# A change to a kernel

A Trainium2 kernel in raw Bass. Each change is traced through the code before it is run; then its result is given, and at the end why.

## The inputs

The reference program's inputs, by name, type and shape:

~~~text
x: float32 [100000, 64]
src: int32 [25000]
dst: int32 [25000]
edge_attr_64: float32 [25000, 64]
L0_gnn_W1: float32 [64, 64]
L0_gnn_b1: float32 [64]
L0_gnn_W2: float32 [64, 64]
L0_gnn_b2: float32 [64]
L1_gnn_W1: float32 [64, 64]
L1_gnn_b1: float32 [64]
L1_gnn_gamma1: float32 [64]
L1_gnn_beta1: float32 [64]
L1_gnn_W2: float32 [64, 64]
L1_gnn_b2: float32 [64]
L1_gnn_gamma2: float32 [64]
L1_gnn_beta2: float32 [64]
L1_gnn_W3: float32 [64, 64]
L1_gnn_b3: float32 [64]
L1_gnn_gamma3: float32 [64]
L1_gnn_beta3: float32 [64]
~~~

## The kernel

This version passes the check below. Parts that the changes do not touch are left out, as marked.

~~~python
import concourse.bass as bass
from concourse import mybir
from contextlib import ExitStack
F32 = mybir.dt.float32
F16 = mybir.dt.float16
I32 = mybir.dt.int32
ACT = mybir.ActivationFunctionType
ALU = mybir.AluOpType
AX = mybir.AxisListType
P = 128
N, E, F = 100000, 25000, 64
HYPER = 3125
EPS = 1e-5
G = 16
CHUNK = P * G
NC = -(-N // CHUNK)
# ... lines 17 to 23 stand in the diff
DUMMY = NP
TILES = -(-E // P)
LANES = 7
STEPS = TILES // LANES
# ... lines 28 to 33 stand in the diff
ROWS2 = TILES - P
# ... lines 35 to 38 left out
HW = F + 1
def node_chunks(table, rows=NP):
    return table[0:rows, :].rearrange("(c p g) f -> c p (g f)", p=P, g=G)
def window_of(i, b):
    return i * (SLOTS // DEPTH) + b // DEPTH
def chunk_of(view, c):
    return view[bass.ds(c, 1), :, :].rearrange("a p n -> (a p) n")
class Net:
    def __init__(self, nc, ctx, args):
        self.nc, self.args = nc, args
        def sb(name, shape, dt=F32):
            return ctx.enter_context(nc.sbuf_tensor(name, shape, dt))
        def dram(name, shape, dt=F32):
            return nc.dram_tensor(name, shape, dt, kind="Internal").ap()
        self.x_copied = ctx.enter_context(nc.semaphore("x_copied"))
        self.zeroed = ctx.enter_context(nc.semaphore("zeroed"))
        self.passed = ctx.enter_context(nc.semaphore("passed"))
# ... lines 56 to 61 stand in the diff
        self.hyper1 = dram("hyper1_rows", (HROWS, HW))
        self.hyper2 = dram("hyper2_rows", (HROWS, HW))
        self.src_padded = dram("src_padded", (TILES, P), I32)
        self.dst_padded = dram("dst_padded", (TILES, P), I32)
        self.same_dst = dram("same_dst", (TILES, P, P))
        self.summed = dram("summed_rows", (STEPS, P, LANES * F))
# ... lines 68 to 70 left out
        self.src_idx = sb("src_idx", [P, TILES], I32)
# ... lines 72 to 76 left out
        self.dinv = sb("dinv", [P, COLS])
        self.far_share = sb("far_share", [P, COLS])
        self.ident = sb("ident", [P, P])
        self.before = sb("before", [P, P])
# ... lines 81 to 86 stand in the diff
        self.gcn_b = sb("gcn_b", [P, 3])
# ... lines 88 to 91 left out
def wait_alone(engine, sem, value, net):
    engine.wait_ge(sem, value)
    engine.sem_inc(net.passed, 1)
class Chain:
    def __init__(self, engine, sem, base=0):
        self.engine, self.sem, self.base, self.n = engine, sem, base, 0
    def __call__(self, instruction):
        self.n += 1
        instruction.then_inc(self.sem, 1)
        self.engine.wait_ge(self.sem, self.base + self.n)
def load_tables(net):
    nc, a = net.nc, net.args
    with ExitStack() as ctx:
        def sb(name, shape, dt=F32):
            return ctx.enter_context(nc.sbuf_tensor(f"load_{name}", shape, dt))
# ... lines 107 to 109 left out
        rows = {n: sb(f"{n}_rows", [P, 2, P], I32) for n in names}
# ... lines 111 to 128 left out
        padded, edges_in, rows_ready, cols_ready = sem("padded"), sem("edges_in"), sem("rows_ready"), sem("cols_ready")
        consts_ready, zero_ready = sem("consts_ready"), sem("zero_ready")
        weights_in, padded_out = sem("weights_in"), sem("padded_out")
        flags_ready, flags_out, dve_step, pool_step = sem("flags_ready"), sem("flags_out"), sem("dve_step"), sem("pool_step")
        with nc.Block() as block:
# ... lines 134 to 173 left out
            def _(pool):
                for name in names:
                    nc.gpsimd.memset(rows[name][:, :, :], PAD_NODE).then_inc(padded, 1)
                for w in net.gcn_w:
# ... lines 178 to 183 stand in the diff
                                        base=0, pattern=[[-1, P]], channel_multiplier=1).then_inc(consts_ready, 1)
# ... lines 185 to 201 left out
            def _(dve):
                step = Chain(dve, dve_step)
# ... lines 204 to 210 stand in the diff
                step(nc.vector.tensor_reduce(last_tile[:, 1:2], worse[:, :], AX.X, ALU.max))
# ... lines 212 to 229 left out
                step(nc.vector.tensor_tensor(reaches[:, :, :], chunk_end[:, :].rearrange("o (c a) -> o c a", a=1).broadcast_to([1, NC, WINDOWS]),
                                             lowest_all[:, :].rearrange("o (a m) -> o a m", a=1).broadcast_to([1, NC, WINDOWS]), ALU.is_gt))
                step(nc.vector.tensor_tensor(reaches[:, :, :], reaches[:, :, :], window_no[:, :, :], ALU.mult))
                step(nc.vector.tensor_reduce(n_windows[:, :], reaches[:, :, :], AX.X, ALU.max))
# ... lines 234 to 240 stand in the diff
                    nc.tensor.transpose(cols[name][:, P:TILES], rows_f[name][0:ROWS2, 1, :],
                                        net.ident[0:ROWS2, 0:ROWS2]).then_inc(cols_ready, 1)
# ... lines 243 to 247 left out
def count_nodes(net):
    nc = net.nc
    half = COLS // 2
    with ExitStack() as ctx:
        def sb(name, shape, dt=F32):
            return ctx.enter_context(nc.sbuf_tensor(f"count_{name}", shape, dt))
        def sem(name):
            return ctx.enter_context(nc.semaphore(f"count_{name}"))
# ... lines 256 to 264 left out
        same = [sb(f"same{i}", [P, LANES, P]) for i in range(2)]
# ... lines 266 to 276 left out
        light_hot, light_used, counted = sem("light_hot"), sem("light_used"), sem("counted")
# ... lines 278 to 280 left out
        dve_step, earlier_ready, earlier_used, degree_ready, root_ready = sem("dve_step"), sem("earlier_ready"), sem("earlier_used"), sem("degree_ready"), sem("root_ready")
        scalars_ready, scalars_out = sem("scalars_ready"), sem("scalars_out")
        dst_rows = net.dst_padded.rearrange("(i u) k -> i u k", u=LANES)
        same_dst = net.same_dst.rearrange("(i u) p k -> i p u k", u=LANES)
# ... lines 285 to 446 left out
        def sb(name, shape, dt=F32):
            return ctx.enter_context(nc.sbuf_tensor(f"h{stage}_{name}", shape, dt))
        src_i, to_i = sb("src_i", [P, LANES], I32), sb("to_i", [P, LANES], I32)
        got, work, scal = sb("got", [P, LANES, F]), sb("work", [P, LANES, F]), sb("scal", [P, LANES, 2])
        mean, scale = sb("mean", [P, LANES]), sb("scale", [P, LANES])
        msg, summed = sb("msg", [P, LANES, HW]), sb("summed", [P, LANES, HW])
        same = sb("same", [P, LANES, P])
        sums = ctx.enter_context(nc.psum_tensor(f"h{stage}_sums", [P, 512], F32))
        idx_ready, gathered, same_in, act_in, act_out, msg_ready, sums_ready, summed_ready, added = (sems[n][0] for n in
            ("h_idx_ready", "h_gathered", "h_same_in", "h_act_in", "h_act_out", "h_msg_ready", "h_sums_ready", "h_summed_ready", "h_added"))
        dve_step, scal_in = sems["h_dve_step"][stage], sems["h_scal_in"][0]
# ... lines 458 to 469 left out
            def _(sp):
                tiles = net.same_dst.rearrange("(i u) p k -> i p u k", u=LANES)
                loop, first = light_rounds(sp)
                with loop as i:
                    r = i + first
                    sp.wait_ge(sums_ready, r)
                    sp.dma_start(same[:, :, :], tiles[bass.ds(i, 1), :, :, :].rearrange("a p u k -> (a p) u k")).then_inc(same_in, 16)
# ... lines 477 to 526 left out
            def _(act):
                loop, first = light_rounds(act)
                with loop as i:
                    r = i + first
                    if stage == 0:
                        act.wait_ge(act_in, 2 * r + 1)
                        nc.scalar.activation(scale[:, :], scale[:, :], ACT.Sqrt, bias=net.eps[:, :], scale=1.0 / F).then_inc(act_out, 1)
                    act.wait_ge(act_in, 2 * r + 2)
                    nc.scalar.activation(msg[:, :, 0:F], work[:, :, :], ACT.Relu).then_inc(act_out, 1 + (stage == 1))
            @block.tensor
            def _(pe):
                loop, first = light_rounds(pe)
                with loop as i:
                    r = i + first
                    pe.wait_ge(msg_ready, r + 1)
                    pe.wait_ge(act_out, 2 * r + 2)
                    pe.wait_ge(same_in, 16 * r + 16)
                    for u in range(LANES):
                        last = nc.tensor.matmul(sums[:, u * HW:(u + 1) * HW], same[:, u, :], msg[:, u, :], start=True, stop=True)
                    last.then_inc(sums_ready, 1)
def hyperedges_to_nodes(net, stage, sems):
# ... lines 548 to 551 left out
    with ExitStack() as ctx:
        def sb(name, shape, dt=F32):
            return ctx.enter_context(nc.sbuf_tensor(f"n{stage}_{name}", shape, dt))
        from_i, src_i, to_i = (sb(n, [P, LANES], I32) for n in ("from_i", "src_i", "to_i"))
        src_row = sb("src_row", [P, LANES, P], I32)
        got, last_got, scal = sb("got", [P, LANES, HW]), sb("last_got", [P, HW]), sb("scal", [P, LANES, 2])
        inverse, mean, mean_t, summed = sb("inverse", [P, LANES]), sb("mean", [P, LANES, F]), sb("mean_t", [F, LANES * P]), sb("summed", [P, LANES * F])
        same, earlier = sb("same", [P, LANES, P]), sb("earlier", [P, LANES, P])
        n_earlier, row, dummy = sb("n_earlier", [P, LANES]), sb("row", [P, LANES]), sb("dummy", [P, 1])
        turned = ctx.enter_context(nc.psum_tensor(f"n{stage}_turned", [P, 1024], F32))
        product = ctx.enter_context(nc.psum_tensor(f"n{stage}_product", [P, 512], F32))
        last_in, idx_ready, to_ready, gathered, row_in, row_used = (sems[n][0] for n in
            ("n_last_in", "n_idx_ready", "n_to_ready", "n_gathered", "n_row_in", "n_row_used"))
        mean_ready, turned_ready, mean_t_ready, product_ready, summed_ready, added, scal_in = (sems[n][0] for n in
            ("n_mean_ready", "n_turned_ready", "n_mean_t_ready", "n_product_ready", "n_summed_ready", "n_added", "n_scal_in"))
        dve_step = sems["n_dve_step"][stage]
# ... lines 568 to 574 left out
        def over(t, width):
            return t.rearrange("p (u o) -> p u o", o=1).broadcast_to([P, LANES, width])
        with nc.Block() as block:
            @block.sync
            def _(sp):
                sp.dma_start(last_got[:, :], table[HYPER - 1:HYPER, :].broadcast_to([P, HW])).then_inc(last_in, 16)
                loop, first = light_rounds(sp)
                with loop as i:
                    r = i + first
                    sp.wait_ge(row_used, r)
                    sp.dma_start(src_row[:, :, :].rearrange("p u k -> p (u k)"),
                                 net.src_padded.rearrange("(s u) k -> s (u k)", u=LANES)[bass.ds(i, 1), :]
                                 .broadcast_to([P, LANES * P])).then_inc(row_in, 16)
# ... lines 588 to 650 left out
            def _(pe):
                def through_w(n, tiles, to_sum):
                    pe.wait_ge(mean_ready, n)
                    for u in range(tiles):
                        last = nc.tensor.matmul(turned[0:F, u * P:(u + 1) * P], mean[:, u, :], to_sum(u), start=True, stop=True)
                    last.then_inc(turned_ready, 1)
                    pe.wait_ge(mean_t_ready, n)
                    for u in range(tiles):
                        last = nc.tensor.matmul(product[:, u * F:(u + 1) * F], mean_t[:, u * P:(u + 1) * P],
                                                net.conv_w[stage][:, :], start=True, stop=True)
                    last.then_inc(product_ready, 1)
                loop, first = light_rounds(pe)
                through_w(first + (stage + 1), 1, lambda u: net.ident[:, :])
# ... lines 664 to 678 stand in the diff
        ticks(i, turn - 1)
    if spills:
# ... lines 681 to 684 left out
def wait_chunks(engine, sem, before, chunks):
    if not isinstance(chunks, int) or chunks > 0:
        engine.wait_ge(sem, chunks + before)
def slot_rounds(k):
    return NC // SLOTS + (k < NC % SLOTS)
def norm_nodes(net):
    nc = net.nc
    with ExitStack() as ctx:
        def sb(name, shape, dt=F32):
            return ctx.enter_context(nc.sbuf_tensor(f"ln_{name}", shape, dt))
        def sem(name):
            return ctx.enter_context(nc.semaphore(f"ln_{name}"))
# ... lines 697 to 702 left out
        mean, var, scale = ([sb(f"{n}{k}", [P, G]) for k in range(SLOTS)] for n in ("mean", "var", "scale"))
# ... lines 704 to 707 left out
        mean_ready, dev_ready, sq_ready, var_ready, root_ready, scale_ready, scaled_ready, h_ready = (
            sem(n) for n in ("mean_ready", "dev_ready", "sq_ready", "var_ready", "root_ready", "scale_ready", "scaled_ready", "h_ready"))
        dve_step, scale_step = sem("dve_step"), sem("scale_step")
        loaded, x_stored, y_stored = ([sem(f"{n}{k}") for k in range(SLOTS)] for n in ("loaded", "x_stored", "y_stored"))
        x1, y = node_chunks(net.x1), node_chunks(net.y)
# ... lines 713 to 728 left out
                def store(c, k, i, kept):
                    sp.wait_ge(x_ready, c + 1)
                    sp.dma_start(chunk_of(x1, c), flat(xt[k])).then_inc(x_stored[k], 16)
# ... lines 732 to 813 left out
def gather_edges(net, layer, sems):
    nc = net.nc
    with ExitStack() as ctx:
        def sb(name, shape, dt=F32):
            return ctx.enter_context(nc.sbuf_tensor(f"e{layer}_{name}", shape, dt))
        src_i = [sb(f"src_i{b}", [P, LANES], I32) for b in range(SLOTS)]
        same = [sb(f"same{b}", [P, LANES, P]) for b in range(SLOTS)]
        got = [sb(f"got{b}", [P, LANES, F]) for b in range(SLOTS)]
        summed = [sb(f"summed{b}", [P, LANES * F]) for b in range(SLOTS)]
        sums = [ctx.enter_context(nc.psum_tensor(f"e{layer}_sums{b}", [P, 512], F32)) for b in range(SLOTS)]
        src_ready, sums_ready, summed_ready, v_copied = (sems[n][0] for n in
            ("src_ready", "sums_ready", "summed_ready", "v_copied"))
        same_in, gathered, summed_out = sems["same_in"], sems["gathered"], sems["summed_out"]
        steps, rounds = layer * STEPS, layer * ROUNDS
        src_cols = net.src_idx[:, :].rearrange("p (m u q) -> p m u q", u=LANES, q=DEPTH)
        same_dst = net.same_dst.rearrange("(m u q) p k -> m q p u k", u=LANES, q=DEPTH)
        with nc.Block() as block:
# ... lines 831 to 847 left out
                def gather(b):
                    for u in range(LANES):
                        pool.indirect_dma_start(out=got[b][:, u, :], out_offset=None, in_=net.y[:, :],
                                                in_offset=bass.IndirectOffsetOnAxis(ap=src_i[b][:, u:u + 1], axis=0)
                                                ).then_inc(gathered[b], 16)
# ... lines 853 to 862 left out
                def take_src(i, b):
                    nc.vector.tensor_copy(src_i[b][:, :], src_cols[:, bass.ds(window_of(i, b), 1), :, b % DEPTH].rearrange("p a u -> p (a u)")
                                          ).then_inc(src_ready, 1)
# ... lines 866 to 878 left out
            def _(act):
                with act.Fori(0, ROUNDS) as i:
                    for b in range(SLOTS):
                        act.wait_ge(summed_ready, i * SLOTS + (steps + b + 1))
                        act.dma_start(chunk_of(net.summed, i * SLOTS + b), summed[b][:, :]).then_inc(summed_out[b], 16)
                for b in range(SLOTS):
                    act.wait_ge(summed_out[b], 16 * (rounds + ROUNDS))
            @block.tensor
            def _(pe):
                def sum_rows(b, i):
                    pe.wait_ge(same_in[b], 16 * (rounds + i) + 16)
                    pe.wait_ge(gathered[b], 16 * LANES * (rounds + i) + 16 * LANES)
                    for u in range(LANES):
                        last = nc.tensor.matmul(sums[b][:, u * F:(u + 1) * F], same[b][:, u, :], got[b][:, u, :],
                                                start=True, stop=True)
                    last.then_inc(sums_ready, 1)
                for b in range(SLOTS):
                    sum_rows(b, 0)
                with pe.Fori(1, ROUNDS) as i:
# ... lines 898 to 905 stand in the diff
        to_add = [sb(f"to_add{b}", [P, LANES, F]) for b in range(SLOTS)]
        dst_i = [sb(f"dst_i{b}", [P, LANES], I32) for b in range(SLOTS)]
# ... lines 908 to 926 stand in the diff
                def stage(i, b):
                    sp.dma_start(to_add[b][:, :, :].rearrange("p u f -> p (u f)"), chunk_of(net.summed, i * SLOTS + b)).then_inc(add_in[b], 16)
# ... lines 929 to 960 left out
            def _(dve):
                def scale(c, k, i, kept):
# ... lines 963 to 966 left out
                def count(c, k, i, kept):
                    for h in range(2):
                        dve.wait_ge(z_ready, 2 * c + (halves + h + 1))
                        unit = z_half(c, k, h, kept)
# ... lines 971 to 994 stand in the diff
                    wait_chunks(act, t_ready, halves, 2 * (c - (SLOTS - 1)))
                    n = act.value_load(net.windows[0:1, bass.ds(c, 1)], min_val=0, max_val=WINDOWS)
                    for u in range(LANES):
                        act.wait_ge(added[u], n * (16 * DEPTH) + 16 * steps)
                    act.dma_start(rows[k][:, :, :].rearrange("p g f -> p (g f)"), chunk_of(v, c)).then_inc(loaded[k], 16)
                def copy(c, k, i, kept):
                    wait_chunks(act, m_ready, halves, 2 * (c - 1))
# ... lines 1002 to 1035 stand in the diff
                                               op0=ALU.mult, op1=ALU.add).then_inc(moments_ready, 1)
                dve.wait_ge(mixed_ready, layer + 1)
# ... lines 1038 to 1040 left out
                dve.wait_ge(root_ready, layer + 1)
                step(nc.vector.reciprocal(root[:, :], root[:, :]))
                step(nc.vector.tensor_tensor(factor[:, :], root[:, :], net.gamma[:, layer:layer + 1], ALU.mult))
# ... lines 1044 to 1060 stand in the diff
        z_in = [sb(f"z_in{k}", [P, G * F]) for k in range(2)]
        normed = [sb(f"normed{k}", [P, G * F]) for k in range(2)]
# ... lines 1063 to 1089 stand in the diff
                chunk_ticks(act, (norm, 0))
# ... lines 1091 to 1097 stand in the diff
                    t.then_inc(t_ready, 1)
                chunk_ticks(pe, (turn, 0))
            @block.vector
            def _(dve):
# ... lines 1102 to 1124 stand in the diff
                        cut = TAIL_P // 16 * 16
                        pool.dma_start(tail[0:cut, :], flat[0:cut, :]).then_inc(stored[k], 16)
# ... lines 1127 to 1133 stand in the diff
        def sems(names, n):
            return {name: [ctx.enter_context(nc.semaphore(f"{name}{k}")) for k in range(n)] for name in names}
        with nc.sbuf_tensor("zero", [P, 2512], F32) as net.zero:
# ... lines 1137 to 1146 left out
        stats = ctx.enter_context(nc.sbuf_tensor("stats", [P, 2 * NC, 6], F32))
        factor = ctx.enter_context(nc.sbuf_tensor("factor", [P, 1], F32))
        offset = ctx.enter_context(nc.sbuf_tensor("offset", [P, 1], F32))
        edge_sems = sems(("src_ready", "sums_ready", "summed_ready", "v_copied"), 1) | sems(("same_in", "gathered", "summed_out"), SLOTS)
# ... lines 1151 to 1164 stand in the diff
    import numpy as np
# ... lines 1166 to 1176 left out
~~~

## The check

Each version is built for the chip and then run in the instruction-level simulator with its race detector on. The run must end, and the outputs must be finite and agree with the reference within bounds. A version can fail by a data race, a semaphore race, a deadlock, NaN or inf, wrong values, a read of memory that it has not written, or a refusal by the build. The simulator fills memory that was never written with NaN and refuses most reads of bytes that still belong to an earlier tile.

## Change 1, to the kernel above

~~~diff
--- before.py
+++ after.py
@@ -17,7 +17,9 @@
 NP = NC * CHUNK
 SLOTS = 4
 KEPT = 36
+KEPT_G = 28
 LOAD_LEAD = 2
+GW = F + 1
 SPILLED = (-(-(NC - KEPT) // 2), (NC - KEPT) // 2)
 TAIL_P = (N - (NC - 1) * CHUNK) // G
 COLS = NC * G
@@ -28,6 +30,7 @@
 ROUNDS = STEPS // SLOTS
 DEPTH = 2
 WINDOWS = STEPS // DEPTH
+TURN_CHUNKS = NC // ROUNDS
 REACH = DEPTH - 1
 EP = TILES * P
 PAD_NODE = NP - 1
@@ -56,6 +59,7 @@
         self.x1 = dram("x1_rows", (NP + P, F))
         self.conv = dram("conv_rows", (NP + P, F))
         self.y = dram("y_rows", (NP, F))
+        self.g = dram("g_rows", (NP, GW))
         self.v = dram("v_rows", (NP + LANES * P, F))
         self.z = dram("z_units", (NC, P, G // 2 * P))
         self.node_scalars = dram("node_scalars", (NP, 2))
@@ -81,6 +85,7 @@
         self.pair_mean = sb("pair_mean", [P, P])
         self.part = sb("part", [P, 1])
         self.eps = sb("eps", [P, 1])
+        self.ones = sb("ones", [F, P])
         self.conv_w = [sb(f"conv_w{i}", [F, F]) for i in range(2)]
         self.conv_b = [sb(f"conv_b{i}", [P, F]) for i in range(2)]
         self.gcn_w = [sb(f"gcn_w{i}", [P, P]) for i in range(3)]
@@ -178,6 +183,7 @@
                     nc.gpsimd.memset(w[:, :], 0.0).then_inc(zero_ready, 1)
                 nc.gpsimd.memset(zero[:, :], 0.0).then_inc(zero_ready, 1)
                 nc.gpsimd.memset(net.eps[:, :], EPS).then_inc(consts_ready, 1)
+                nc.gpsimd.memset(net.ones[:, :], 1.0).then_inc(consts_ready, 1)
                 step = Chain(pool, pool_step)
                 step(nc.gpsimd.memset(net.ident[:, :], 0.0))
                 nc.gpsimd.affine_select(out=net.ident[:, :], in_=net.ident[:, :], compare_op=ALU.not_equal, fill=1.0,
@@ -204,7 +210,7 @@
                 dve.wait_ge(edges_in, 144)
                 for name in names:
                     nc.vector.tensor_copy(rows_f[name][:, :, :], rows[name][:, :, :]).then_inc(rows_ready, 1)
-                dve.wait_ge(consts_ready, 7)
+                dve.wait_ge(consts_ready, 8)
                 dve.wait_ge(rows_ready, 3)
                 step(nc.vector.tensor_tensor(rows_f["next"][:, :, :], rows_f["dst"][:, :, :], rows_f["next"][:, :, :], ALU.is_gt))
                 step(nc.vector.tensor_reduce(worse[:, :], rows_f["next"][:, :, :], AX.X, ALU.max))
@@ -234,7 +240,7 @@
                 step(nc.vector.tensor_copy(net.windows[:, :], n_windows[:, :]))
             @block.tensor
             def _(pe):
-                pe.wait_ge(consts_ready, 7)
+                pe.wait_ge(consts_ready, 8)
                 pe.wait_ge(rows_ready, 3)
                 for name in ("src", "dst"):
                     nc.tensor.transpose(cols[name][:, 0:P], rows_f[name][:, 0, :], net.ident[:, :]).then_inc(cols_ready, 1)
@@ -664,15 +670,15 @@
                 with loop as i:
                     r = i + first
                     through_w(r + (stage + 2), LANES, lambda u: same[:, u, :])
-def chunk_ticks(engine, *stages, peeled=1, spills=True):
+def chunk_ticks(engine, *stages, peeled=1, spills=True, kept=KEPT):
     last_lag = max(lag for _, lag in stages)
-    turn = KEPT // SLOTS if spills else NC // SLOTS
+    turn = kept // SLOTS if spills else NC // SLOTS
     def ticks(i, at, k_range=range(SLOTS)):
         for k in k_range:
             for step, lag in stages:
                 n = SLOTS * at + k - lag
                 if 0 <= n < NC:
-                    step(SLOTS * i + (k - lag), n % SLOTS, i + (n // SLOTS - at), n < KEPT)
+                    step(SLOTS * i + (k - lag), n % SLOTS, i + (n // SLOTS - at), n < kept)
     for i in range(peeled):
         ticks(i, i)
     with engine.Fori(peeled, turn) as i:
@@ -898,8 +904,148 @@
                     for b in range(SLOTS):
                         pe.wait_ge(summed_ready, i * SLOTS + (steps + b + 1 - SLOTS))
                         sum_rows(b, i)
-def add_and_transform(net, layer, sems, stats, z_kept):
+def round_slots(q):
+    return len(range(q, TURN_CHUNKS, SLOTS))
+def normalise_and_gather(net, layer, sems, affine, g_kept):
     nc = net.nc
+    with ExitStack() as ctx:
+        def sb(name, shape, dt=F32):
+            return ctx.enter_context(nc.sbuf_tensor(f"g{layer}_{name}", shape, dt))
+        src_i = [sb(f"src_i{b}", [P, LANES], I32) for b in range(SLOTS)]
+        same = [sb(f"same{b}", [P, LANES, P]) for b in range(SLOTS)]
+        got = [sb(f"got{b}", [P, LANES, GW]) for b in range(SLOTS)]
+        summed = [sb(f"summed{b}", [P, LANES, F]) for b in range(SLOTS)]
+        edge_offset = sb("edge_offset", [P, LANES, F])
+        g_in = [sb(f"g_in{q}", [P, G, GW]) for q in range(SLOTS)]
+        v_out = [sb(f"v_out{q}", [P, G, F]) for q in range(SLOTS)]
+        node_offset = [sb(f"node_offset{q}", [P, G, F]) for q in range(2)]
+        sums = [ctx.enter_context(nc.psum_tensor(f"g{layer}_sums{b}", [P, 512], F32)) for b in range(SLOTS)]
+        src_ready, sums_ready, summed_ready, v_ready, norm_step = (sems[n][0] for n in
+            ("src_ready", "sums_ready", "summed_ready", "v_ready", "norm_step"))
+        same_in, gathered, summed_out, g_loaded, v_stored = (sems[n] for n in ("same_in", "gathered", "summed_out", "x_in", "stored"))
+        steps, rounds = layer * STEPS, layer * ROUNDS
+        past = layer - 1
+        src_cols = net.src_idx[:, :].rearrange("p (m u q) -> p m u q", u=LANES, q=DEPTH)
+        same_dst = net.same_dst.rearrange("(m u q) p k -> m q p u k", u=LANES, q=DEPTH)
+        v, g = node_chunks(net.v), node_chunks(net.g)
+        kept_rounds = KEPT_G // TURN_CHUNKS
+        steps_of_round = 2 * SLOTS + 2 * TURN_CHUNKS
+        factor_row, offset_row = affine[:, 0, :], affine[:, 1, :]
+        def over(t, n):
+            return t.rearrange("p (o f) -> p o f", o=1).broadcast_to([P, n, F])
+        def in_turn(edge_step, chunk):
+            for b in range(SLOTS):
+                edge_step(b)
+                for j in range(2 * b, min(2 * b + 2, TURN_CHUNKS)):
+                    chunk(j)
+        def by_rounds(engine, work):
+            work(0, True)
+            with engine.Fori(1, kept_rounds) as i:
+                work(i, True)
+            with engine.Fori(kept_rounds, ROUNDS - 1) as i:
+                work(i, False)
+            work(ROUNDS - 1, False)
+        with nc.Block() as block:
+            @block.sync
+            def _(sp):
+                def work(i, kept):
+                    def edge_step(b):
+                        if not isinstance(i, int) or i > 0:
+                            sp.wait_ge(sums_ready, i * SLOTS + (steps + b + 1 - SLOTS))
+                        sp.dma_start(same[b][:, :, :], same_dst[bass.ds(window_of(i, b), 1), b % DEPTH, :, :, :]
+                                     .rearrange("a p u k -> (a p) u k")).then_inc(same_in[b], 16)
+                    def chunk(j):
+                        if not kept:
+                            last = j - SLOTS if j >= SLOTS else (round_slots(j) - 1) * SLOTS + j - TURN_CHUNKS
+                            sp.wait_ge(v_ready, i * TURN_CHUNKS + (past * NC + last + 1))
+                            sp.dma_start(g_in[j % SLOTS][:, :, :].rearrange("p g f -> p (g f)"), chunk_of(g, i * TURN_CHUNKS + j)
+                                         ).then_inc(g_loaded[j % SLOTS], 16)
+                    in_turn(edge_step, chunk)
+                by_rounds(sp, work)
+            @block.gpsimd
+            def _(pool):
+                def gather(b):
+                    for u in range(LANES):
+                        pool.indirect_dma_start(out=got[b][:, u, :], out_offset=None, in_=net.g[:, :],
+                                                in_offset=bass.IndirectOffsetOnAxis(ap=src_i[b][:, u:u + 1], axis=0)
+                                                ).then_inc(gathered[b], 16)
+                for b in range(SLOTS):
+                    pool.wait_ge(src_ready, steps + b + 1)
+                    gather(b)
+                with pool.Fori(1, ROUNDS) as i:
+                    for b in range(SLOTS):
+                        pool.wait_ge(sums_ready, i * SLOTS + (steps + b + 1 - SLOTS))
+                        wait_alone(pool, src_ready, i * SLOTS + (steps + b + 1), net)
+                        gather(b)
+            @block.vector
+            def _(dve):
+                def take_src(i, b):
+                    nc.vector.tensor_copy(src_i[b][:, :], src_cols[:, bass.ds(window_of(i, b), 1), :, b % DEPTH].rearrange("p a u -> p (a u)")
+                                          ).then_inc(src_ready, 1)
+                def work(i, kept):
+                    step = Chain(dve, norm_step, (i + past * ROUNDS) * steps_of_round)
+                    def edge_step(b):
+                        dve.wait_ge(summed_out[b], 16 * (rounds + i))
+                        dve.wait_ge(sums_ready, i * SLOTS + (steps + b + 1))
+                        got_sums = sums[b][:, 0:LANES * GW].rearrange("p (u f) -> p u f", f=GW)
+                        step(nc.vector.tensor_tensor(summed[b][:, :, :], got_sums[:, :, 0:F], over(factor_row, LANES), ALU.mult))
+                        step(nc.vector.tensor_tensor(edge_offset[:, :, :], over(offset_row, LANES),
+                                                     got_sums[:, :, F:GW].broadcast_to([P, LANES, F]), ALU.mult))
+                        nc.vector.tensor_tensor(summed[b][:, :, :], summed[b][:, :, :], edge_offset[:, :, :], ALU.add).then_inc(summed_ready, 1)
+                        if not (isinstance(i, int) and i == ROUNDS - 1):
+                            take_src(i + 1, b)
+                    def chunk(j):
+                        c, q = i * TURN_CHUNKS + j, j % SLOTS
+                        if kept:
+                            rows = g_kept[:, bass.ds(c, 1), :, 0:F].rearrange("p a g f -> p (a g) f")
+                        else:
+                            dve.wait_ge(g_loaded[q], 16 * ((i - kept_rounds) * round_slots(q) + (past * (ROUNDS - kept_rounds) * round_slots(q) + j // SLOTS + 1)))
+                            rows = g_in[q][:, :, 0:F]
+                        dve.wait_ge(v_stored[q], 16 * (i * round_slots(q) + (past * ROUNDS * round_slots(q) + j // SLOTS)))
+                        step(nc.vector.tensor_tensor(v_out[q][:, :, :], rows, over(factor_row, G), ALU.mult))
+                        step(nc.vector.tensor_tensor(node_offset[j % 2][:, :, :], over(offset_row, G),
+                                                     net.dinv[:, bass.ds(c * G, G)].rearrange("p (g o) -> p g o", o=1).broadcast_to([P, G, F]), ALU.mult))
+                        nc.vector.tensor_tensor(v_out[q][:, :, :], v_out[q][:, :, :], node_offset[j % 2][:, :, :], ALU.add).then_inc(v_ready, 1)
+                    in_turn(edge_step, chunk)
+                    assert step.n == steps_of_round
+                for b in range(SLOTS):
+                    take_src(0, b)
+                by_rounds(dve, work)
+            @block.scalar
+            def _(act):
+                def work(i, kept):
+                    def edge_step(b):
+                        act.wait_ge(summed_ready, i * SLOTS + (steps + b + 1))
+                        act.dma_start(chunk_of(net.summed, i * SLOTS + b), summed[b][:, :, :].rearrange("p u f -> p (u f)")
+                                      ).then_inc(summed_out[b], 16)
+                    def chunk(j):
+                        act.wait_ge(v_ready, i * TURN_CHUNKS + (past * NC + j + 1))
+                        act.dma_start(chunk_of(v, i * TURN_CHUNKS + j), v_out[j % SLOTS][:, :, :].rearrange("p g f -> p (g f)")
+                                      ).then_inc(v_stored[j % SLOTS], 16)
+                    in_turn(edge_step, chunk)
+                by_rounds(act, work)
+                for b in range(SLOTS):
+                    act.wait_ge(summed_out[b], 16 * (rounds + ROUNDS))
+                    act.wait_ge(v_stored[b], 16 * ROUNDS * round_slots(b) * layer)
+            @block.tensor
+            def _(pe):
+                def sum_rows(b, i):
+                    pe.wait_ge(same_in[b], 16 * (rounds + i) + 16)
+                    pe.wait_ge(gathered[b], 16 * LANES * (rounds + i) + 16 * LANES)
+                    for u in range(LANES):
+                        last = nc.tensor.matmul(sums[b][:, u * GW:(u + 1) * GW], same[b][:, u, :], got[b][:, u, :],
+                                                start=True, stop=True)
+                    last.then_inc(sums_ready, 1)
+                for b in range(SLOTS):
+                    sum_rows(b, 0)
+                with pe.Fori(1, ROUNDS) as i:
+                    for b in range(SLOTS):
+                        pe.wait_ge(summed_ready, i * SLOTS + (steps + b + 1 - SLOTS))
+                        sum_rows(b, i)
+def add_and_transform(net, layer, sems, stats, out_kept):
+    nc = net.nc
+    final = layer == 2
+    n_kept = KEPT if final else KEPT_G
     with ExitStack() as ctx:
         def sb(name, shape, dt=F32):
             return ctx.enter_context(nc.sbuf_tensor(f"t{layer}_{name}", shape, dt))
@@ -908,19 +1054,28 @@
         rows = [sb(f"rows{k}", [P, G, F]) for k in range(SLOTS)]
         turned = [sb(f"turned{k}", [P, G * F]) for k in range(2)]
         z_out = [sb(f"z_out{k}", [P, G * F]) for k in range(2)]
-        t_ps = [ctx.enter_context(nc.psum_tensor(f"t{layer}_t_ps{k}", [P, G * F], F32)) for k in range(2)]
-        m_ps = [ctx.enter_context(nc.psum_tensor(f"t{layer}_m_ps{k}", [P, G * F], F32)) for k in range(2)]
+        t_ps = [ctx.enter_context(nc.psum_tensor(f"t{layer}_t_ps{h}", [P, 512], F32)) for h in range(2)]
+        m_ps = [ctx.enter_context(nc.psum_tensor(f"t{layer}_m_ps{h}", [P, 512], F32)) for h in range(2)]
+        if not final:
+            b_ps = [ctx.enter_context(nc.psum_tensor(f"t{layer}_b_ps{k}", [P, G * F], F32)) for k in range(2)]
+            g_out = [sb(f"g_out{k}", [P, G, GW]) for k in range(2)]
         dst_ready, scaled_ready, t_ready, turned_ready, m_ready, z_ready, counted = (sems[n][0] for n in
             ("dst_ready", "scaled_ready", "t_ready", "turned_ready", "m_ready", "z_ready", "counted"))
-        add_in, added, loaded, z_stored = sems["add_in"], sems["added"], sems["loaded"], sems["z_stored"]
-        v = node_chunks(net.v)
+        back_ready, g_ready = sems["b_t_ready"][0], sems["rows_ready"][0]
+        add_in, added, loaded, out_stored = sems["add_in"], sems["added"], sems["loaded"], sems["z_stored"]
+        v, g = node_chunks(net.v), node_chunks(net.g)
+        stored_before = [layer * (NC - NC // 2), layer * (NC // 2)]
         dst_cols = net.dst_idx[:, :].rearrange("p (m u q) -> p m u q", u=LANES, q=DEPTH)
         steps, rounds = layer * STEPS, layer * ROUNDS
         chunks, halves = layer * NC, 2 * layer * NC
         def z_half(c, k, h, kept):
+            if kept and final:
+                return out_kept[:, bass.ds(c * (G * F) + h * 512, 512)]
+            return z_out[k % 2][:, h * 512:(h + 1) * 512]
+        def g_rows(c, k, kept):
             if kept:
-                return z_kept[:, bass.ds(c * (G * F) + h * 512, 512)]
-            return z_out[k % 2][:, h * 512:(h + 1) * 512]
+                return out_kept[:, bass.ds(c, 1), :, :].rearrange("p a g f -> p (a g) f")
+            return g_out[k % 2][:, :, :]
         with nc.Block() as block:
             @block.sync
             def _(sp):
@@ -971,24 +1126,39 @@
                         if isinstance(c, int) and c == NC - 1:
                             unit = unit.rearrange("q (j p) -> q j p", p=P)[:, :, 0:TAIL_P]
                         nc.vector.bn_stats(stats[:, bass.ds(2 * c + h, 1), :].rearrange("p a s -> p (a s)"), unit).then_inc(counted, 1)
-                chunk_ticks(dve, (scale, 0), (count, 3))
+                def back_rows(c, k, i, kept):
+                    dve.wait_ge(back_ready, c + (chunks + 1))
+                    if not kept:
+                        dve.wait_ge(out_stored[k % 2], 16 * (2 * i + (k // 2 + stored_before[k % 2])))
+                    dinv = net.dinv[:, bass.ds(c * G, G)].rearrange("p (g o) -> p g o", o=1)
+                    nc.vector.tensor_tensor(g_rows(c, k, kept)[:, :, 0:F], b_ps[k % 2][:, :].rearrange("p (g f) -> p g f", g=G),
+                                            dinv.broadcast_to([P, G, F]), ALU.mult)
+                    nc.vector.tensor_scalar(g_rows(c, k, kept)[:, :, F:GW], dinv, 1.0, None, ALU.mult).then_inc(g_ready, 1)
+                chunk_ticks(dve, (scale, 0), (count, 3), *([] if final else [(back_rows, 3)]), kept=n_kept)
             @block.tensor
             def _(pe):
                 def turn(c, k, i, kept):
                     pe.wait_ge(scaled_ready, c + (chunks + 1))
-                    wait_chunks(pe, turned_ready, halves, 2 * (c - 1))
                     for j in range(G // 2):
-                        t = nc.tensor.transpose(t_ps[k % 2][:, j * P:(j + 1) * P],
+                        if j % 4 == 0:
+                            wait_chunks(pe, turned_ready, halves, 2 * c + (j // 4 - 1))
+                        t = nc.tensor.transpose(t_ps[j // 4][:, j % 4 * P:(j % 4 + 1) * P],
                                                 rows[k][:, 2 * j:2 * j + 2, :].rearrange("p g f -> p (g f)"), net.ident[:, :])
                         if j % 4 == 3:
                             t.then_inc(t_ready, 1)
                 def product(c, k, i, kept):
-                    wait_chunks(pe, z_ready, halves, 2 * (c - 1))
                     for h in range(2):
+                        wait_chunks(pe, z_ready, halves, 2 * c + (h - 1))
                         pe.wait_ge(turned_ready, 2 * c + (halves + h + 1))
-                        nc.tensor.matmul(m_ps[k % 2][:, h * 512:(h + 1) * 512], net.gcn_w[layer][:, :],
+                        nc.tensor.matmul(m_ps[h][:, :], net.gcn_w[layer][:, :],
                                          turned[k % 2][:, h * 512:(h + 1) * 512], start=True, stop=True).then_inc(m_ready, 1)
-                chunk_ticks(pe, (turn, 0), (product, 1))
+                def back(c, k, i, kept):
+                    pe.wait_ge(z_ready, 2 * c + (halves + 2))
+                    wait_chunks(pe, g_ready, chunks, c - 1)
+                    for j in range(G // 2):
+                        t = nc.tensor.transpose(b_ps[k % 2][:, j * P:(j + 1) * P], z_out[k % 2][:, j * P:(j + 1) * P], net.ident[:, :])
+                    t.then_inc(back_ready, 1)
+                chunk_ticks(pe, (turn, 0), (product, 1), *([] if final else [(back, 2)]), kept=n_kept)
             @block.scalar
             def _(act):
                 def load(c, k, i, kept):
@@ -1002,34 +1172,43 @@
                     for h in range(2):
                         part = slice(h * 512, (h + 1) * 512)
                         act.wait_ge(t_ready, 2 * c + (halves + h + 1))
-                        nc.scalar.activation(turned[k % 2][:, part], t_ps[k % 2][:, part], ACT.Copy).then_inc(turned_ready, 1)
+                        nc.scalar.activation(turned[k % 2][:, part], t_ps[h][:, :], ACT.Copy).then_inc(turned_ready, 1)
                 def relu(c, k, i, kept):
-                    if not kept:
+                    if not final:
                         wait_chunks(act, counted, halves, 2 * (c - 1))
-                        act.wait_ge(z_stored[k % 2], 16 * (2 * i + k // 2 - KEPT // 2 + layer * SPILLED[k % 2]))
+                        wait_chunks(act, back_ready, chunks, c - 1)
+                    elif not kept:
+                        wait_chunks(act, counted, halves, 2 * (c - 1))
+                        act.wait_ge(out_stored[k % 2], 16 * (2 * i + (k // 2 - KEPT // 2 + stored_before[k % 2])))
                     for h in range(2):
                         act.wait_ge(m_ready, 2 * c + (halves + h + 1))
-                        nc.scalar.activation(z_half(c, k, h, kept), m_ps[k % 2][:, h * 512:(h + 1) * 512], ACT.Relu,
+                        nc.scalar.activation(z_half(c, k, h, kept), m_ps[h][:, :], ACT.Relu,
                                              bias=net.gcn_b[:, layer:layer + 1]).then_inc(z_ready, 1)
-                    if not kept:
+                    if final and not kept:
                         act.wait_ge(z_ready, 2 * c + (halves + 2))
-                        act.dma_start(chunk_of(net.z, c), z_out[k % 2][:, :]).then_inc(z_stored[k % 2], 16)
-                chunk_ticks(act, (load, 0), (copy, LOAD_LEAD), (relu, LOAD_LEAD + 1))
+                        act.dma_start(chunk_of(net.z, c), z_out[k % 2][:, :]).then_inc(out_stored[k % 2], 16)
+                def store(c, k, i, kept):
+                    act.wait_ge(g_ready, c + (chunks + 1))
+                    act.dma_start(chunk_of(g, c), g_rows(c, k, kept).rearrange("p g f -> p (g f)")).then_inc(out_stored[k % 2], 16)
+                chunk_ticks(act, (load, 0), (copy, LOAD_LEAD), (relu, LOAD_LEAD + 1), *([] if final else [(store, LOAD_LEAD + 2)]), kept=n_kept)
                 for k in range(2):
-                    act.wait_ge(z_stored[k], 16 * SPILLED[k] * (layer + 1))
-def batch_norm_factors(net, layer, sems, stats, factor, offset):
+                    act.wait_ge(out_stored[k], 16 * (stored_before[k] + (SPILLED[k] if final else NC // 2 + (k < NC % 2))))
+def batch_norm_factors(net, layer, sems, stats, factor, offset, affine):
     nc = net.nc
     with ExitStack() as ctx:
         def sb(name, shape, dt=F32):
             return ctx.enter_context(nc.sbuf_tensor(f"f{layer}_{name}", shape, dt))
         mv, moments, mean, var, square, root = sb("mv", [P, 2]), sb("moments", [P, 2]), sb("mean", [P, 1]), sb("var", [P, 1]), sb("square", [P, 1]), sb("root", [P, 1])
         mixed = ctx.enter_context(nc.psum_tensor(f"f{layer}_mixed", [P, 512], F32))
-        moments_ready, mixed_ready, var_ready, root_ready, dve_step = (sems[n][0] for n in
-            ("moments_ready", "mixed_ready", "var_ready", "root_ready", "factor_step"))
+        moments_ready, mixed_ready, var_ready, root_ready, dve_step, diagonal_ready, affine_ready = (sems[n][0] for n in
+            ("moments_ready", "mixed_ready", "var_ready", "root_ready", "factor_step", "diagonal_ready", "affine_ready"))
+        final = layer == 2
+        diagonal = sb("diagonal", [F, 2 * F])
+        affine_ps = ctx.enter_context(nc.psum_tensor(f"f{layer}_affine_ps", [P, 512], F32))
         with nc.Block() as block:
             @block.vector
             def _(dve):
-                step = Chain(dve, dve_step, layer * 8)
+                step = Chain(dve, dve_step, layer * 9)
                 step(nc.vector.bn_aggr(mv[:, :], stats[:, :, :].rearrange("p c s -> p (c s)")))
                 step(nc.vector.tensor_copy(moments[:, 0:1], mv[:, 0:1]))
                 nc.vector.scalar_tensor_tensor(out=moments[:, 1:2], in0=mv[:, 0:1], scalar=mv[:, 0:1], in1=mv[:, 1:2],
@@ -1044,17 +1223,25 @@
                 step(nc.vector.tensor_tensor(offset[:, :], mean[:, :], factor[:, :], ALU.mult))
                 step(nc.vector.tensor_tensor(offset[:, :], net.beta[:, layer:layer + 1], offset[:, :], ALU.subtract))
                 assert step.n == 8
+                if not final:
+                    for n, column in enumerate((factor, offset)):
+                        nc.vector.tensor_scalar(diagonal[:, n * F:(n + 1) * F], net.ident[0:F, 0:F], column[0:F, :], None, ALU.mult
+                                                ).then_inc(diagonal_ready, 1)
+                    dve.wait_ge(affine_ready, layer + 1)
+                    step(nc.vector.tensor_copy(affine[:, :, :].rearrange("p n f -> p (n f)"), affine_ps[:, 0:2 * F]))
             @block.tensor
             def _(pe):
                 pe.wait_ge(moments_ready, layer + 1)
                 nc.tensor.matmul(mixed[:, 0:2], net.pair_mean[:, :], moments[:, :], start=True, stop=True).then_inc(mixed_ready, 1)
+                if not final:
+                    pe.wait_ge(diagonal_ready, 2 * (layer + 1))
+                    nc.tensor.matmul(affine_ps[:, 0:2 * F], net.ones[:, :], diagonal[:, :], start=True, stop=True).then_inc(affine_ready, 1)
             @block.scalar
             def _(act):
                 act.wait_ge(var_ready, layer + 1)
                 nc.scalar.activation(root[:, :], var[:, :], ACT.Sqrt, bias=net.eps[:, :]).then_inc(root_ready, 1)
 def normalise(net, layer, sems, factor, offset, out, z_kept):
     nc = net.nc
-    final = layer == 2
     with ExitStack() as ctx:
         def sb(name, shape, dt=F32):
             return ctx.enter_context(nc.sbuf_tensor(f"b{layer}_{name}", shape, dt))
@@ -1063,27 +1250,27 @@
         rows = [sb(f"rows{k}", [P, G, F]) for k in range(SLOTS)]
         ps = [ctx.enter_context(nc.psum_tensor(f"b{layer}_ps{k}", [P, G * F], F32)) for k in range(SLOTS)]
         normed_ready, t_ready, rows_ready = (sems[n][0] for n in ("normed_ready", "b_t_ready", "rows_ready"))
-        z_loaded, stored, x_in = sems["z_loaded"], sems["stored"], sems["x_in"]
-        y, x1 = node_chunks(net.y), node_chunks(net.x1)
+        z_loaded, stored, x_in = sems["z_loaded"], sems["out_stored"], sems["x_in"]
+        x1 = node_chunks(net.x1)
         out_chunks = node_chunks(out, (NC - 1) * CHUNK)
         chunks = layer * NC
+        loaded_before = [layer * (NC - KEPT_G) // TURN_CHUNKS * round_slots(k) for k in range(SLOTS)]
         with nc.Block() as block:
             @block.sync
             def _(sp):
                 def load(c, k, i, kept):
                     if not kept:
-                        wait_chunks(sp, normed_ready, chunks, c - 1)
+                        wait_chunks(sp, normed_ready, 0, c - 1)
                         sp.dma_start(z_in[k % 2][:, :], chunk_of(net.z, c)).then_inc(z_loaded[k % 2], 16)
-                    if final:
-                        sp.wait_ge(stored[k], 16 * (i + layer * slot_rounds(k)))
-                        sp.dma_start(rows[k][:, :, :].rearrange("p g f -> p (g f)"), chunk_of(x1, c)).then_inc(x_in[k], 16)
+                    sp.wait_ge(stored[k], 16 * i)
+                    sp.dma_start(rows[k][:, :, :].rearrange("p g f -> p (g f)"), chunk_of(x1, c)).then_inc(x_in[k], 16)
                 chunk_ticks(sp, (load, 0))
             @block.scalar
             def _(act):
                 def norm(c, k, i, kept):
                     wait_chunks(act, t_ready, chunks, c - 1)
                     if not kept:
-                        act.wait_ge(z_loaded[k % 2], 16 * (2 * i + k // 2 - KEPT // 2 + layer * SPILLED[k % 2]) + 16)
+                        act.wait_ge(z_loaded[k % 2], 16 * (2 * i + k // 2 - KEPT // 2) + 16)
                     z = z_kept[:, bass.ds(c * (G * F), G * F)] if kept else z_in[k % 2][:, :]
                     nc.scalar.activation(normed[k % 2][:, :], z, ACT.Identity, bias=offset[:, :], scale=factor[:, :]
                                          ).then_inc(normed_ready, 1)
@@ -1091,7 +1278,7 @@
             @block.tensor
             def _(pe):
                 def turn(c, k, i, kept):
-                    pe.wait_ge(normed_ready, c + (chunks + 1))
+                    pe.wait_ge(normed_ready, c + 1)
                     wait_chunks(pe, rows_ready, chunks, c - (SLOTS - 1))
                     for j in range(G // 2):
                         t = nc.tensor.transpose(ps[k][:, j * P:(j + 1) * P], normed[k % 2][:, j * P:(j + 1) * P], net.ident[:, :])
@@ -1102,23 +1289,15 @@
                 def finish(c, k, i, kept):
                     dve.wait_ge(t_ready, c + (chunks + 1))
                     got = ps[k][:, :].rearrange("p (g f) -> p g f", g=G)
-                    if final:
-                        dve.wait_ge(x_in[k], 16 * i + 16)
-                        nc.vector.tensor_tensor(rows[k][:, :, :], got, rows[k][:, :, :], ALU.add).then_inc(rows_ready, 1)
-                    else:
-                        dve.wait_ge(stored[k], 16 * (i + layer * slot_rounds(k)))
-                        nc.vector.tensor_tensor(rows[k][:, :, :], got,
-                                                net.dinv[:, bass.ds(c * G, G)].rearrange("p (g o) -> p g o", o=1).broadcast_to([P, G, F]),
-                                                ALU.mult).then_inc(rows_ready, 1)
+                    dve.wait_ge(x_in[k], 16 * (i + loaded_before[k]) + 16)
+                    nc.vector.tensor_tensor(rows[k][:, :, :], got, rows[k][:, :, :], ALU.add).then_inc(rows_ready, 1)
                 chunk_ticks(dve, (finish, 0))
             @block.gpsimd
             def _(pool):
                 def store(c, k, i, kept):
                     pool.wait_ge(rows_ready, c + (chunks + 1))
                     flat = rows[k][:, :, :].rearrange("p g f -> p (g f)")
-                    if not final:
-                        pool.dma_start(chunk_of(y, c), flat).then_inc(stored[k], 16)
-                    elif not (isinstance(c, int) and c == NC - 1):
+                    if not (isinstance(c, int) and c == NC - 1):
                         pool.dma_start(chunk_of(out_chunks, c), flat).then_inc(stored[k], 16)
                     else:
                         tail = out[(NC - 1) * CHUNK:N, :].rearrange("(p g) f -> p (g f)", g=G)
@@ -1127,7 +1306,7 @@
                         pool.dma_start(tail[cut:TAIL_P, :], flat[cut:TAIL_P, :]).then_inc(stored[k], 16)
                 chunk_ticks(pool, (store, 0))
                 for k in range(SLOTS):
-                    pool.wait_ge(stored[k], 16 * (slot_rounds(k) * (layer + 1) + (final and k == 0)))
+                    pool.wait_ge(stored[k], 16 * (slot_rounds(k) + (k == 0)))
 def build_network(nc, args, out, upto=99):
     with ExitStack() as ctx:
         net = Net(nc, ctx, args)
@@ -1151,14 +1330,20 @@
         node_sems = sems(("add_in",), SLOTS) | sems(("added",), LANES)
         node_sems |= sems(("dst_ready", "scaled_ready", "t_ready", "turned_ready", "m_ready", "z_ready", "counted"), 1)
         node_sems |= sems(("z_stored",), 2) | sems(("loaded",), SLOTS)
-        norm_sems = sems(("normed_ready", "b_t_ready", "rows_ready"), 1) | sems(("z_loaded",), 2) | sems(("stored", "x_in"), SLOTS)
-        factor_sems = sems(("moments_ready", "mixed_ready", "var_ready", "root_ready", "factor_step"), 1)
-        for layer in range(3):
-            gather_edges(net, layer, edge_sems)
-            with nc.sbuf_tensor(f"z_kept{layer}", [P, KEPT * G * F], F32) as z_kept:
-                add_and_transform(net, layer, node_sems, stats, z_kept)
-                batch_norm_factors(net, layer, factor_sems, stats, factor, offset)
-                normalise(net, layer, norm_sems, factor, offset, out, z_kept)
+        norm_sems = sems(("normed_ready", "b_t_ready", "rows_ready", "v_ready", "norm_step"), 1) | sems(("z_loaded",), 2)
+        norm_sems |= sems(("stored", "out_stored", "x_in"), SLOTS)
+        factor_sems = sems(("moments_ready", "mixed_ready", "var_ready", "root_ready", "factor_step", "diagonal_ready", "affine_ready"), 1)
+        affine = ctx.enter_context(nc.sbuf_tensor("affine", [P, 2, F], F32))
+        gather_edges(net, 0, edge_sems)
+        for layer in range(2):
+            with nc.sbuf_tensor(f"g_kept{layer}", [P, KEPT_G, G, GW], F32) as g_kept:
+                add_and_transform(net, layer, node_sems | norm_sems, stats, g_kept)
+                batch_norm_factors(net, layer, factor_sems, stats, factor, offset, affine)
+                normalise_and_gather(net, layer + 1, edge_sems | norm_sems, affine, g_kept)
+        with nc.sbuf_tensor("z_kept", [P, KEPT * G * F], F32) as z_kept:
+            add_and_transform(net, 2, node_sems | norm_sems, stats, z_kept)
+            batch_norm_factors(net, 2, factor_sems, stats, factor, offset, affine)
+            normalise(net, 2, norm_sems, factor, offset, out, z_kept)
 _INS = ["x", "src", "dst", "L0_gnn_W1", "L0_gnn_b1", "L0_gnn_W2", "L0_gnn_b2"] + [
     f"L1_gnn_{n}{i}" for i in (1, 2, 3) for n in ("W", "b", "gamma", "beta")]
 def kernel(**inputs):
~~~

### Trace

1. Hunks, in order.
 - Constants: KEPT_G=28, GW=65, TURN_CHUNKS. Here NC=49, TILES=196, STEPS=28, ROUNDS=7, so TURN_CHUNKS=7.
 - Net: DRAM `g` (NP x 65) and SBUF `ones` [64,128]. `load_tables`: memset of `ones`, `consts_ready` 7 to 8.
 - `chunk_ticks`: a `kept` parameter.
 - New `normalise_and_gather`: four PSUM banks, `g_in`, `v_out`, `node_offset`, `edge_offset`; semaphores `v_ready`, `norm_step`, and `x_in` and `stored` reused.
 - `add_and_transform`: `t_ps` and `m_ps` become one bank per half; `b_ps`, `g_out`, `back`, `back_rows` and `store` are new.
 - `batch_norm_factors`: `diagonal`, `affine_ps`, `affine`, nine steps per layer.
 - `normalise`: last layer only, on `out_stored`. `build_network`: rewired.

2. Constants. One memset adds one increment to `consts_ready`, and both printed waits become 8. Other waits on it, if any, stand in left-out lines.

3. Algebra. Formerly y = (z*factor+offset)*dinv. Now g holds z*dinv in columns 0..63 and dinv in column 64. The edge result is sum(g)*factor + offset*sum(dinv), and the own row is g*factor + offset*dinv. These agree with the former values. `ones.T @ diagonal`, with `diagonal` = ident times a column, puts factor[f] and offset[f] on every partition of `affine`. Both columns are waited for through `step` before the diagonal reads them.

4. Factor step counts. The non-final layers make 8+1 steps at bases 0 and 9; layer 2 starts at 18 and makes 8. `diagonal_ready` reaches 2 and 4, and `affine_ready` 1 and 2. Closed.

5. PSUM space. `t_ps` 2 banks, `m_ps` 2, `b_ps` 2x2: 8 of 8. The new gather uses 4, with 7*65=455 columns out of 512. The factor block uses 2. It fits if the left-out lines 908-926 allocate no PSUM.

6. SBUF. `g_kept` is 28*16*65*4=116480 bytes. The gather adds 448+14336+7280+7168+1792+16640+16384+8192=72240, so 188720. Printed persistent buffers (`src_idx` 784, `dinv` and `far_share` 6272, `ident`, `before`, `pair_mean`, `ones` 2048, weights and biases about 2572, `stats` 2352, `affine` 512) make about 14.5 KB, for roughly 203.3 KB. The usable size is about 212992 bytes, leaving over 9 KB for the left-out buffers. The old layer had 147456 for `z_kept`, about 40.4 KB beside it and 13.5 KB persistent, near 201.4 KB, so the peak grows by only about 2 KB. The full total cannot be formed.

7. Do `t_ps` and `m_ps` keep their reuse order? `turn` for chunk c waits for `turned_ready` 2c-1 before half 0, which is the copy of (c-1, half 0), and 2c before half 1. For c=0 the values -1 and 0 are skipped. `product` waits for `z_ready` 2c-1 and 2c, the relus of chunk c-1. ACT reads one bank while PE writes the other, so the bank collision the Trainium skill warns of is excluded.

8. `z_out` and `b_ps`. Relu c waits for `counted` 2(c-1) and `back_ready` c-1, so both readers of chunk c-2 are done. `back` waits for `z_ready` 2c+2 and `g_ready` c-1, which means `back_rows` of c-2 has read that pair of banks. `back_rows` increments only on its second instruction. VectorE is a strict FIFO and, per the Trainium skill, drains between operations, so the earlier write and PSUM read are finished by that increment.

9. `g_out`. At c=28 (i=7, k=0) `back_rows` waits for 16*14 on the even semaphore: chunks 0..26 even are 14 stores. At c=29 the odd count is also 14. A later store on that semaphore cannot be issued until this wait passes, so the sum is exactly the issued total. Layer ends are 25 and 24; layer 2 starts from 50 and 48 and adds 7 and 6 spilled. All agree.

10. Can the longer pipeline lock? ACT tick t does load t, copy t-2, relu t-3, store t-4. Store t-4 needs DVE tick t-1, which needs load t-1 and PE's `back` at tick t-2. That PE tick needs copy t-3 and relu t-4, both in ACT tick t-1. Everything points to earlier ticks. DVE's `back_rows` c at tick c+3 needs store c-2, at ACT tick c+2. No cycle.

11. Lag 4 in `chunk_ticks`. In the loop at=6 gives n=20..23, kept, i-1, and c starts from 0 at i=1. Chunk 48 needs a trip beyond the former lag of 3. That tail stands in lines left out; the function computes `last_lag`, and nothing printed contradicts its use there.

12. Gather rounds. `in_turn` gives chunks (0,1), (2,3), (4,5), (6). `by_rounds` does 0, 1..3 kept, 4..5 not kept, then 6, so chunks 0..27 are kept. Steps per round are 8+14=22, matching the assert. `src_ready` receives 4+6*4=28 per layer, equal to STEPS.

13. `g_in` reuse. `round_slots` is 2,2,2,1. For j=0 `last`=-3, the previous round's j=4 in slot 0; for j=3 -4, the previous j=3; for j=6 it is 2. `g_loaded` at i=4: j=0 waits for 16, j=4 for 32; layer 2 starts 6 loads higher in slots 0..2 and 3 in slot 3. SP's wait for j=4 needs `v_ready` of j=0, whose `same` and `g_in` loads SP issued earlier, so no lock.

14. `v_out` and `summed`. `v_stored` waits for every earlier store of that slot: j=4 in round 0 waits for 16. The end waits are 16*7*rs*layer. `summed[b]` waits for 16*(rounds+i). The in-place adds follow `step` waits on both inputs, which the Trainium skill requires for a same-engine read after write. The wait on `sums_ready` covers `got`, `same` and `src_i` reuse. PE rewrites `sums[b]` only after `summed_ready`, beyond both stepped PSUM reads.

15. Operands. The edge multiplications have one PSUM input each, with the other from `affine` in SBUF. `g_kept[:, ds(c,1), :, 0:F]` merges an axis of one with a step of 65, which is regular.

16. Removed waits and final `normalise`. `b_t_ready` and `rows_ready` reach 98 after two layers, which is `chunks` for layer 2. `normed_ready` and `z_loaded` start at zero. `x_in` has had 6*rs loads, and `loaded_before` = 2*21//7*rs gives the same. `out_stored` is fresh, ending at 14,12,12,12. ACT drains `g` and `v` before its block ends.

17. Forecast. No fault was found. The riskiest new access is `back_rows` overwriting `g_out` while its store may be running; `dve.wait_ge(out_stored[k % 2], ...)` closes it with exact counts. What remains uncertain is the unseen tail of `chunk_ticks` and the SBUF total. A pass is expected.

Verdict before the run: it passes the check (chance of passing: 82 in 100).

### Result

The version passed the check.

## Why change 1 passed

A near version failed with a data race:

~~~text
RaceCondition: Single-core race (core 0)
WRITE(g1_g_in0) without proper synchronization with prior op WRITE(g1_g_in0) that updates x_in0 to 32, but this WRITE only waited on x_in0 >= 16. Both are SDMA packets (numbered per (queue, engine) ring, over the whole run, in the order their producers registered them): prior is packets on HWDGE queue of SP (qSPDynamicHW) engines 0,1,2,3,4,5,6,7,8,9,10,11,12,13,14,15 (#282 on engine 0); current is packets on HWDGE queue of SP (qSPDynamicHW) engines 0,1,2,3,4,5,6,7,8,9,10,11,12,13,14,15 (#287 on engine 0): same ring (engine 0), but no packet from #282 up to (not including) #287 carries DMB or W [cut]
[cut]
~~~

From that version to this one (the hunks that bear on the fault; 4 others are left out):

~~~diff
--- before.py
+++ after.py
@@ -957,5 +957,6 @@
                     def chunk(j):
                         if not kept:
-                            sp.wait_ge(v_ready, i * TURN_CHUNKS + (past * NC + j + 1 - SLOTS))
+                            last = j - SLOTS if j >= SLOTS else (round_slots(j) - 1) * SLOTS + j - TURN_CHUNKS
+                            sp.wait_ge(v_ready, i * TURN_CHUNKS + (past * NC + last + 1))
                             sp.dma_start(g_in[j % SLOTS][:, :, :].rearrange("p g f -> p (g f)"), chunk_of(g, i * TURN_CHUNKS + j)
                                          ).then_inc(g_loaded[j % SLOTS], 16)
~~~

The easiest place to break was the reload of `g_in`. Seven chunks per round go through four slots by `j % SLOTS`, so slot 0 serves j=0 and j=4, and across a round boundary its last user lies three chunks back, not four. `last = j - SLOTS if j >= SLOTS else (round_slots(j) - 1) * SLOTS + j - TURN_CHUNKS` gives -3 for j=0, -2 for j=1, -1 for j=2 and -4 for j=3.

In layer 1, round 5, j=0, SP now waits for `v_ready` 35-3+1=33, so chunk 32 (round 4, j=4) has been loaded, read and finished.

The near version waited for `j + 1 - SLOTS`, which gives 32. That covers only chunks up to 31. The last slot-0 load it implied was chunk 28, whose DVE wait is 16. Chunk 32 raises `x_in0` to 32. The message says exactly this: the later write of `g1_g_in0` had only waited on `x_in0 >= 16`. The pair is likely the round-4 j=4 load and the round-5 j=0 load.

Both ran on the same SP ring. The deciding rule is that a shared ring does not order two DMA writes, so here a completion semaphore must be waited for; the Trainium skill states it in "DMA: Bandwidth & Descriptors", and the message applies it.

The trace in hindsight. The forecast was right. Step 13 decided it: it recomputed `last` for j=0, 3 and 6 and found the true previous user of the slot, although step 17 called `back_rows` the riskiest access.

Step 6 is false: "448" for `src_i` should be 4*7*4=112, so "72240" is 71904 and "188720" is 188384; "about 40.4 KB" came to 40048 bytes.

Step 8 is false in its reason: "drains between operations, so the earlier write and PSUM read are finished"; the Trainium skill says the DRAIN is not a data-visibility fence. The checker accepted that pair; the chip was not run.

Step 5 is false where it calls lines 908-926 "left-out": they stand in the diff, and the only PSUM tensors they allocate are `t_ps`, `m_ps` and `b_ps`.

The pass settles the build and the simulator for the doubts in steps 6 and 11, which rested on left-out allocations and the unseen tail of `chunk_ticks`.

To carry over. When a round's chunk count is not a multiple of the slot count and slots restart each round, compute for each j, the first ones of a round above all, which chunk last used its slot, and check that the reload's wait reaches that chunk and not simply the one `SLOTS` earlier.
